# A change to a kernel

A Trainium2 kernel in raw Bass. Each change is traced through the code before it is run; then its result is given, and at the end why.

## The inputs

From the reference program:

~~~python
kernel_name = 'mk_decoder_preln_d4_seqx_r4_b31c81'
~~~

The reference program's inputs, by name, type and shape:

~~~text
x: float32 [16, 100, 256]
ctx_1024: float32 [16, 361, 256]
mask_Bx1x1xS2_bk0: bool [16, 1, 1, 361]
L0_attn_Wq: float32 [512, 256]
L0_attn_Wk: float32 [512, 256]
L0_attn_Wv: float32 [1024, 256]
L0_attn_Wg: float32 [1024, 256]
L0_attn_Wo: float32 [256, 1024]
L0_attn_gn_weight: float32 [1024]
L0_attn_gn_bias: float32 [1024]
L0_xattn_W: float32 [256, 512]
L0_xattn_b: float32 [256]
L0_ffn_Wg: float32 [256, 16]
L0_ffn_bg: float32 [16]
L0_ffn_W1: float32 [16, 256, 1024]
L0_ffn_b1: float32 [16, 1024]
L0_ffn_W2: float32 [16, 1024, 256]
L0_ffn_b2: float32 [16, 256]
L1_attn_W_dq: float32 [128, 256]
L1_attn_W_uq: float32 [256, 128]
L1_attn_W_dkv: float32 [128, 256]
L1_attn_W_uk: float32 [256, 128]
L1_attn_W_uv: float32 [256, 128]
L1_attn_W_o: float32 [256, 256]
L1_xattn_Wq: float32 [256, 1024]
L1_xattn_bq: float32 [1024]
L1_xattn_Wk: float32 [256, 1024]
L1_xattn_bk: float32 [1024]
L1_xattn_Wv: float32 [256, 1024]
L1_xattn_bv: float32 [1024]
L1_xattn_Wo: float32 [1024, 256]
L1_xattn_bo: float32 [256]
L1_ffn_w1: float32 [1024, 256]
L1_ffn_b1: float32 [1024]
L1_ffn_w2: float32 [256, 1024]
L1_ffn_b2: float32 [256]
L2_attn_in_proj_w: float32 [1024, 256]
L2_attn_conv_w: float32 [512, 64, 4]
L2_attn_conv_b: float32 [512]
L2_attn_ln_g: float32 [512]
L2_attn_ln_b: float32 [512]
L2_attn_fc_w: float32 [256, 512]
L2_attn_fc_b: float32 [256]
L2_attn_cproj_w: float32 [512, 256]
L2_attn_cproj_b: float32 [512]
L2_attn_out_w: float32 [256, 512]
L2_xattn_Wq: float32 [256, 256]
L2_xattn_bq: float32 [256]
L2_xattn_Wk: float32 [256, 256]
L2_xattn_bk: float32 [256]
L2_xattn_Wv: float32 [256, 256]
L2_xattn_bv: float32 [256]
L2_xattn_Wo: float32 [256, 256]
L2_xattn_bo: float32 [256]
L2_ffn_ln1_weight: float32 [256]
L2_ffn_ln1_bias: float32 [256]
L2_ffn_ln2_weight: float32 [256]
L2_ffn_ln2_bias: float32 [256]
L2_ffn_qkv_weight: float32 [512, 256]
L2_ffn_proj_weight: float32 [256, 256]
L2_ffn_router_weight: float32 [256, 8]
L2_ffn_moe_w1: float32 [8, 256, 1024]
L2_ffn_moe_w2: float32 [8, 1024, 256]
L3_attn_Wqkv: float32 [256, 768]
L3_attn_bqkv: float32 [768]
L3_attn_Wout: float32 [256, 256]
L3_attn_bout: float32 [256]
L3_attn_rel_emb: float32 [1023, 16]
L3_xattn_Wq: float32 [256, 1024]
L3_xattn_Wk: float32 [256, 1024]
L3_xattn_Wv: float32 [256, 1024]
L3_xattn_Wo: float32 [1024, 256]
L3_ffn_W_r: float32 [256, 256]
L3_ffn_W_k: float32 [256, 256]
L3_ffn_W_v: float32 [256, 256]
L3_ffn_mu_r: float32 [256]
L3_ffn_mu_k: float32 [256]
~~~

## The kernel

This version passes the check below. Parts that the changes do not touch are left out, as marked.

~~~python
from contextlib import ExitStack
import numpy as np
import concourse.bass as bass
import concourse.mybir as mybir
F32 = mybir.dt.float32
BF16 = mybir.dt.bfloat16
F32R = mybir.dt.float32r
U32 = mybir.dt.uint32
U8 = mybir.dt.uint8
ALU = mybir.AluOpType
ACT = mybir.ActivationFunctionType
AX = mybir.AxisListType
B, T, D = 16, 100, 256
S2 = 361
# ... lines 15 to 19 left out
BANK = 512
# ... lines 21 to 23 left out
KC = len(KEY_CHUNKS)
# ... lines 25 to 29 left out
RET_HEADS, RET_D, RET_V = 8, 64, 128
# ... lines 31 to 34 left out
    def tick(self):
        self.n += self.step
        return self.sem
    def at(self, n):
        return self.sem, self.base + n * self.step
# ... lines 40 to 62 left out
    def emptied(self, key, n=1):
        return self.of[key][0].free, self.of[key][2] + n
class Core:
    def __init__(self, nc, A, stack):
# ... lines 67 to 69 left out
        sb = lambda name, shape, dt=F32: stack.enter_context(nc.sbuf_tensor(name, shape, dt))
# ... lines 71 to 107 left out
class Stage:
# ... lines 109 to 140 left out
    def row(self, name, n=T):
        src = self.core.A[name]
        w, ready = self.sb(name, [P, src.shape[1]]), self.loaded()
        self.core.nc.sync.dma_start(w[0:n, :], src.broadcast_to([n, src.shape[1]])).then_inc(ready.tick(), 16)
# ... lines 145 to 194 left out
    def tensor(self, b, turns):
        pass
    def scalar(self, b):
        pass
    def vector(self, b):
        pass
    def gpsimd(self, b):
        pass
# ... lines 203 to 205 left out
    def vector(self, b):
        self.norm.vector_measure(b)
        if b % GB == 1 and b > GB:
            self.vector_transposed(b // GB - 1)
        if b % GB == GB - 1:
            self.norm.vector_group(b // GB)
    def gpsimd(self, b):
        if b % GB == GB - 1:
            self.norm.gpsimd_group(b // GB)
    def scalar(self, b):
        if b % GB == 1 and b > GB:
            self.scalar_transposed(b // GB - 1)
        if b % GB == GB - 1:
            self.norm.scalar_group(b // GB)
    def tensor(self, b, turns):
        if b % GB == 1 and b > GB:
            self.tensor_transpose(b // GB - 1, turns)
# ... lines 223 to 262 left out
    def tensor():
        nc.tensor.wait_ge(*ident_loaded.at(1))
        for b in range(B):
            first.tensor(b, turns)
    def scalar():
        for b in range(B):
            first.scalar(b)
    def vector():
        nc.vector.memset(k.minus_half[:], -0.5).then_inc(half_set.tick(), 1)
        for b in range(B):
            if b % GB == 0:
                nc.vector.wait_ge(*loaded[b // GB].at(1))
            first.vector(b)
    def gpsimd():
        nc.gpsimd.wait_ge(*half_set.at(1))
        for b in range(B):
            first.gpsimd(b)
    sync(), tensor(), scalar(), vector(), gpsimd()
    k.nxt = first
# ... lines 282 to 287 left out
def retention(k):
    nc = k.nc
    pe, act, dve, pool = nc.tensor, nc.scalar, nc.vector, nc.gpsimd
    with k.stage() as s:
        QC, VW = RET_HEADS * RET_D // P, RET_HEADS * RET_V
# ... lines 293 to 306 left out
        small = s.ring("gn_small", 2, [P, RET_HEADS, 9])
# ... lines 308 to 317 left out
        one, two = Turns(k.singles), Turns(k.pairs)
# ... lines 319 to 468 left out
                    dve.tensor_tensor(kept[b % 2][0:T, :, :], two.tile(("scores", b))[0:T, :, 0:QC * T], decay[0:T],
                                      ALU.mult).then_inc(two.free(("scores", b)), 1)
# ... lines 471 to 540 left out
def context_linear(k):
    nc = k.nc
    pe, act, dve, pool = nc.tensor, nc.scalar, nc.vector, nc.gpsimd
    with k.stage() as s:
# ... lines 545 to 551 left out
        one = Turns(k.singles)
# ... lines 553 to 569 left out
        def scalar():
            k.cur.scalar_rest()
            for b in range(B):
                k.nxt.scalar(b)
        def vector():
# ... lines 575 to 581 left out
            dve.tensor_copy(spread[:], mean[:].unsqueeze(2).broadcast_to([P, DC * B, T])).then_inc(spread_done.tick(), 1)
# ... lines 583 to 591 left out
        def gpsimd():
            for b in range(B):
                k.nxt.gpsimd(b)
        sync(), tensor(), scalar(), vector(), gpsimd()
class Router:
# ... lines 597 to 605 left out
        self.rank, self.probs = s.sb("rank", [P, B, E]), s.sb("probs", [P, B, E])
        self.chosen = s.sb("chosen", [P, 2 * B * E], BF16)
        self.small = s.sb("routing_small", [P, 6, B])
# ... lines 609 to 631 left out
    def scalar(self):
        act = self.k.nc.scalar
        act.wait_ge(*self.shifted.at(1))
        act.activation(self.probs[0:T], self.probs[0:T], ACT.Exp).then_inc(self.exp_done.tick(), 1)
# ... lines 636 to 641 left out
    def vector(self, turns):
        k, dve, E, cap, top = self.k, self.k.nc.vector, self.E, self.cap, self.top
        step, small = k.dve_step, self.small
        logits, work, probs = self.logits[0:T], self.work[0:T], self.probs[0:T]
        over = lambda v: v.unsqueeze(2).broadcast_to([T, B, E])
        each = self.iota[0:T, :].unsqueeze(1).broadcast_to([T, B, E])
        top1, total, inverse, best, lost = (small[0:T, i, :] for i in range(5))
        scores = turns.tile("logits")[0:T, 0:B * E].rearrange("p (b e) -> p b e", b=B)
# ... lines 650 to 659 left out
        dve.tensor_tensor(probs, logits, over(top1), ALU.subtract).then_inc(self.shifted.tick(), 1)
        dve.wait_ge(*self.exp_done.at(1))
        dve.tensor_reduce(total, probs, AX.X, ALU.add).then_inc(step.tick(), 1)
        dve.wait_ge(*step.now())
        dve.reciprocal(inverse, total).then_inc(step.tick(), 1)
        dve.wait_ge(*step.now())
        dve.tensor_tensor(probs, probs, over(inverse), ALU.mult).then_inc(step.tick(), 1)
        dve.wait_ge(*step.now())
        dve.wait_ge(*self.iota_loaded.at(1))
        for n in range(top):
# ... lines 670 to 679 left out
            dve.tensor_tensor(work, self.onehot[n][0:T], probs, ALU.mult).then_inc(step.tick(), 1)
# ... lines 681 to 690 left out
        else:
            dve.tensor_tensor(chosen, self.onehot[0][0:T], self.onehot[1][0:T],
                              ALU.add).then_inc(self.chosen_set.tick(), 1)
            dve.tensor_tensor(small[0:T, 4, :], self.gate[0][0:T], self.gate[1][0:T], ALU.add).then_inc(step.tick(), 1)
            dve.wait_ge(*step.now())
            dve.reciprocal(small[0:T, 5, :], small[0:T, 4, :]).then_inc(step.tick(), 1)
# ... lines 697 to 806 left out
        one = Turns(k.singles)
# ... lines 808 to 895 left out
        def gpsimd():
            rows.gpsimd_place(k.xn, lambda b: None)
            rows.gpsimd_fetch()
        tensor(), sync(), scalar(), vector(), gpsimd()
class SelfAttention:
    def __init__(self, k, s, items, width_of, mask=None):
# ... lines 902 to 904 left out
        self.keys, self.probs = s.ring("keys_by_head", 2, [P, HEADS, n]), s.ring("probs", 3, [P, 8, n])
        self.small, self.pT = s.ring("softmax_small", 5, [P, 4, 8]), s.ring("probsT", 2, [P, 8, n])
# ... lines 907 to 912 left out
        self.one, self.two = Turns(k.singles), Turns(k.pairs)
    def steps(self):
        return range(2 * self.items + 4)
    def vector_mask(self):
        k, dve, n = self.k, self.k.nc.vector, self.n
        dve.wait_ge(*self.table_loaded.at(1))
        dve.tensor_copy(self.mask_table[0:n], self.table[0:n, :].unsqueeze(1).broadcast_to([n, 4, n])
                        ).then_inc(self.mask_set.tick(), 1)
        dve.tensor_copy(self.ident[:], k.ident[:]).then_inc(self.mask_set.tick(), 1)
    def tensor_scores(self, step, qT, cols):
# ... lines 923 to 926 left out
        for q in range(2):
            h0, out = 8 * half + 4 * q, bank.t[0:n, q, 0:4 * n].rearrange("p (h s) -> p h s", h=4)
            ins = pe.matmul(out, qT[:, half, cols], self.keys[i % 2][:, h0:h0 + 4, 0:n], start=True,
# ... lines 930 to 935 left out
    def tensor_transposes(self, step):
        pe, n = self.k.nc.tensor, self.width_of(step // 2)
        for q in range(2):
# ... lines 939 to 941 left out
            for h in range(4):
                ins = pe.transpose(bank.t[0:n, h * n:(h + 1) * n], self.probs[step % 3][0:n, 4 * q + h, 0:n],
                                   self.k.ident[0:n, 0:n])
            ins.then_inc(bank.full, 1)
    def tensor_out(self, step, value_of):
# ... lines 947 to 950 left out
        if half == 0:
            pe.wait_ge(*self.one.emptied(("values", i)))
# ... lines 953 to 956 left out
    def scalar_exp(self, step):
        act, n = self.k.nc.scalar, self.width_of(step // 2)
        sm, p = self.small[step % 5], self.probs[step % 3]
        S = self.two.tile(("scores", step))[0:n, :, 0:4 * n].rearrange("p q (h s) -> p q h s", h=4)
# ... lines 961 to 967 left out
    def vector_keys(self, i, kT, cols):
# ... lines 969 to 973 left out
        for c in range(DC):
            dve.tensor_tensor(self.keys[i % 2][:, 8 * c:8 * c + 8, 0:n],
                              kT[:, c, cols].unsqueeze(1).broadcast_to([P, 8, n]),
                              self.head_mask[:].unsqueeze(2).broadcast_to([P, 8, n]),
                              ALU.mult).then_inc(self.keys_done.tick(), 1)
    def vector_max(self, step):
        k, dve, n = self.k, self.k.nc.vector, self.width_of(step // 2)
        sm = self.small[step % 5]
        S = self.two.tile(("scores", step))[0:n, :, 0:4 * n].rearrange("p q (h s) -> p q h s", h=4)
# ... lines 983 to 989 left out
    def vector_transposed(self, step):
        k, dve, n = self.k, self.k.nc.vector, self.width_of(step // 2)
        sm, pT = self.small[step % 5], self.pT[step % 2]
# ... lines 993 to 1002 left out
    def vector_out(self, step, wait_out_used):
        dve, i, half = self.k.nc.vector, step // 2, step % 2
        n, sm, key = self.width_of(step // 2), self.small[step % 5], ("out", step)
# ... lines 1006 to 1009 left out
        dve.tensor_tensor(self.out[i % 3][0:n, half * P:(half + 1) * P].rearrange("p (h d) -> p h d", h=8),
                          self.one.tile(key)[0:n, 0:P].rearrange("p (h d) -> p h d", h=8),
                          sm[0:n, 3, :].unsqueeze(2).broadcast_to([n, 8, 16]),
                          ALU.mult).then_inc(self.one.free(key), 1)
def latent_attention(k):
    nc = k.nc
    pe, act, dve, pool = nc.tensor, nc.scalar, nc.vector, nc.gpsimd
    with k.stage() as s:
# ... lines 1018 to 1027 left out
        values = s.ring("values", 3, [P, D])
        att = SelfAttention(k, s, B, lambda i: T, "causal")
        x_added = s.flag("x_added")
        one = att.one
        cols = lambda b: slice(b * T, (b + 1) * T)
        def tensor():
# ... lines 1034 to 1067 left out
            for n in att.steps():
                if n < 2 * B:
                    b = n // 2
                    if n % 2 == 0:
                        bank = one.claim(pe, ("values", b))
# ... lines 1073 to 1079 left out
                if 2 <= n < 2 * B + 2:
                    att.tensor_out(n - 2, lambda b, h: values[b % 3][0:T, h * 16:(h + 1) * 16])
                if 1 <= n < 2 * B + 1:
                    att.tensor_transposes(n - 1)
        def scalar():
# ... lines 1085 to 1094 left out
            for n in att.steps():
                if n < 2 * B:
                    b = n // 2
                    if n % 2 == 0:
                        act.wait_ge(*one.full(("values", b)))
                        if b >= 3:
                            act.wait_ge(*one.full(("out", 2 * b - 5)))
                        act.activation(values[b % 3][0:T, :], one.tile(("values", b))[0:T, 0:D],
                                       ACT.Copy).then_inc(one.free(("values", b)), 1)
# ... lines 1104 to 1137 left out
        def gpsimd():
            for b in range(B):
                k.nxt.gpsimd(b)
        tensor(), scalar(), vector(), gpsimd()
def cross_attention(k, tag, hd, biased, masked):
# ... lines 1143 to 1145 left out
    FEAT = HEADS * hd
    FC, per = FEAT // P, P // hd
    QC, UNITS, W = min(4, FC), HEADS // 2, 64
    N, QUNITS = B * UNITS, QC * per // 2
    pieces = [(kc, lo) for kc in range(KC) for lo in range(0, FEAT, BANK)]
    with k.stage() as s:
# ... lines 1152 to 1154 left out
        if biased:
# ... lines 1156 to 1159 left out
            q_plain = s.ring("queries", 2, [P, QC, T])
# ... lines 1161 to 1163 left out
        kT, v = s.ring("kT", 4, [P, 2, S2 + 1], F32R), s.ring("values", 2, [P, KC, FEAT])
        probs, pT = s.ring("probs", 3, [P, 2, S2]), s.ring("probsT", 2, [P, KC, 2, T])
        small, o = s.ring("softmax_small", 5, [P, 4, 2]), s.ring("heads_out", 2, [P, FEAT])
# ... lines 1167 to 1181 left out
        one, two = Turns(k.singles), Turns(k.pairs)
# ... lines 1183 to 1202 left out
        def ahead(n, queries, keys, values, context):
            (qb, m0), (kb, m), (vb, i), cb = q_at(n), k_at(n), v_at(n), context_at(n)
            if 0 <= qb < B:
                queries(qb, m0)
            if 0 <= kb < B:
                keys(kb, m)
            if 0 <= vb < B:
                values(vb, *pieces[i], i)
            if 0 <= cb < B:
                context(cb)
# ... lines 1213 to 1216 left out
        def sync():
# ... lines 1218 to 1220 left out
            for b in range(B):
# ... lines 1222 to 1224 left out
                if masked:
                    if b >= 2:
                        sp.wait_ge(*hide_done.at(b - 1))
                    sp.dma_start(mask[b % 2][0:T, :], k.A["mask"][0:1, b * S2:(b + 1) * S2].broadcast_to([T, S2])
                                 ).then_inc(mask_loaded[b % 2].tick(), 16)
        def tensor():
            def context(b, c, lo, n):
                return [parts[b % 2][:, i, c, lo:lo + n] for i in range(2)]
            def queries(b, m0):
# ... lines 1234 to 1243 left out
            def keys(b, m):
# ... lines 1245 to 1248 left out
                gemm(pe, bank.t[:, 0:S2 + 1],
                     split_pairs([([w[:, c, m * P:(m + 1) * P] for w in wk], context(b, c, 0, S2 + 1))
                                  for c in range(DC)])).then_inc(bank.full, 1)
            def values(b, kc, lo, i):
                (k0, kn), n = KEY_CHUNKS[kc], min(BANK, FEAT - lo)
                bank = one.claim(pe, ("v", b, i))
                if (b, i) == (0, 0):
                    pe.wait_ge(*w_lo.at(2))
                if i == 0:
                    pe.wait_ge(*ctx_lo.at(b + 1))
                gemm(pe, bank.t[0:kn, 0:n], split_pairs([(context(b, c, k0, kn), [w[:, c, lo:lo + n] for w in wv])
                                                         for c in range(DC)])).then_inc(bank.full, 1)
# ... lines 1261 to 1281 left out
            def transposes(n):
                for half, kcs in enumerate((range(KC - 1), range(KC - 1, KC))):
                    bank = one.claim(pe, ("pT", n, half))
                    if half == 0:
                        pe.wait_ge(*exp_done(n))
                    for j, kc in enumerate(kcs):
                        k0, kn = KEY_CHUNKS[kc]
                        for i in range(2):
                            ins = pe.transpose(bank.t[0:kn, (2 * j + i) * T:(2 * j + i + 1) * T],
                                               probs[n % 3][0:T, i, k0:k0 + kn], k.ident[0:T, 0:T])
                    ins.then_inc(bank.full, 1)
            def heads(n):
                b, u = n // UNITS, n % UNITS
                bank = one.claim(pe, ("heads", n))
# ... lines 1296 to 1305 left out
            def heads_transposed(b):
                pe.wait_ge(*one.emptied(("heads", (b + 1) * UNITS - 1)))
# ... lines 1308 to 1313 left out
            def out(b):
                bank = one.claim(pe, ("out", b))
                for c0, cn in head_pieces(b):
                    pe.wait_ge(*one.emptied(("oT", b, c0)))
                if b == 0:
                    pe.wait_ge(*wo_loaded.at(1))
                gemm(pe, bank.t[0:T, 0:D], [(oT[b % 2][:, c, :], wo[:, c, :]) for c in range(FC)]).then_inc(bank.full, 1)
            k.cur.tensor_rest(one)
            for n in range(-UNITS, N + 5):
                if 0 <= n < N:
# ... lines 1324 to 1330 left out
                if 0 <= n - 2 < N:
                    heads(n - 2)
                if 0 <= n - 1 < N:
                    transposes(n - 1)
                if n < N:
                    ahead(n, queries, keys, values, lambda b: None)
        def scalar():
            def context(b):
# ... lines 1339 to 1342 left out
            def queries(b, m0):
# ... lines 1344 to 1362 left out
            def keys(b, m):
# ... lines 1364 to 1374 left out
            def values(b, kc, lo, i):
                if biased:
                    return
                (k0, kn), n = KEY_CHUNKS[kc], min(BANK, FEAT - lo)
                act.wait_ge(*one.full(("v", b, i)))
                if i == 0 and b >= 2:
                    act.wait_ge(*one.full(("heads", (b - 1) * UNITS - 1)))
                if i == 0 and b < 2:
                    act.wait_ge(*w_lo.at(2))
                act.activation(v[b % 2][0:kn, kc, lo:lo + n], one.tile(("v", b, i))[0:kn, 0:n],
                               ACT.Copy).then_inc(one.free(("v", b, i)), 1)
            def exponents(n):
                sm, p = small[n % 5], probs[n % 3]
                source, done = (p[0:T], exp_count.tick()) if masked else (two.tile(("scores", n))[0:T, :, 0:S2],
                                                                          two.free(("scores", n)))
                act.wait_ge(*(two.emptied(("scores", n)) if masked else max_done.at(n + 1)))
                if n >= 3 and not masked:
                    act.wait_ge(*one.full(("pT", n - 3, 1)))
                for i in range(2):
                    ins = act.activation(p[0:T, i, :], source[:, i, :], ACT.Exp, bias=sm[0:T, 1, i:i + 1],
                                         scale=-1.0 if masked else scale, accum_out=sm[0:T, 2, i:i + 1])
                ins.then_inc(done, 1)
# ... lines 1397 to 1409 left out
            context(0)
            k.cur.scalar_rest()
            for n in range(-UNITS, N + 5):
                if 0 <= n < N:
                    exponents(n)
# ... lines 1415 to 1418 left out
                if n < N:
                    ahead(n, queries, keys, values, context)
        def vector():
            def context(b):
# ... lines 1423 to 1431 left out
            def queries(b, m0):
                turn, key = q_turn(b, m0), ("q", b, m0)
                src = one.tile(key)[:, 0:QC * T].rearrange("p (m t) -> p m t", m=QC)
                if biased:
# ... lines 1436 to 1441 left out
                    dve.tensor_tensor(qp[:], src, bq[:, m0:m0 + QC].unsqueeze(2).broadcast_to([P, QC, T]),
                                      ALU.add).then_inc(one.free(key), 1)
                    src = qp[:]
                if per > 2:
# ... lines 1446 to 1453 left out
                    for c in range(QC):
                        dve.tensor_tensor(q[turn % 2][:, 0, per * c:per * (c + 1), :],
                                          qs[:, 0, c, :].bitcast(F32).unsqueeze(1).broadcast_to([P, per, T]),
                                          head_mask[:].unsqueeze(2).broadcast_to([P, per, T]),
# ... lines 1458 to 1468 left out
            def keys(b, m):
# ... lines 1470 to 1478 left out
            def values(b, kc, lo, i):
# ... lines 1480 to 1483 left out
                if i == 0 and b >= 2:
                    dve.wait_ge(*one.full(("heads", (b - 1) * UNITS - 1)))
# ... lines 1486 to 1490 left out
            def maxima(n):
                sm, p, S, b = small[n % 5], probs[n % 3], two.tile(("scores", n)), n // UNITS
                dve.wait_ge(*two.full(("scores", n)))
                if n >= 5:
                    dve.wait_ge(*one.emptied(("heads", n - 5)))
# ... lines 1496 to 1508 left out
            def transposed(n):
                sm = small[n % 5]
# ... lines 1511 to 1513 left out
                if n >= 2:
                    dve.wait_ge(*one.full(("heads", n - 2)))
# ... lines 1516 to 1521 left out
            def heads(n, recip_at):
                b, u, sm, key = n // UNITS, n % UNITS, small[n % 5], ("heads", n)
                first, width = 2 * u * hd % W, W + (hd if W > hd else 0)
                dve.wait_ge(*one.full(key))
                dve.wait_ge(*recip_at)
                if u == 0 and b >= 2:
                    c0, cn = head_pieces(b)[-1]
                    dve.wait_ge(*one.full(("oT", b - 2, c0)))
                dve.tensor_tensor(o[b % 2][0:T, 2 * u * hd:2 * (u + 1) * hd].rearrange("p (i d) -> p i d", i=2),
                                  one.tile(key)[0:T, first:first + 2 * width].rearrange("p (i d) -> p i d", i=2)[:, :, 0:hd],
                                  sm[0:T, 3, :].unsqueeze(2).broadcast_to([T, 2, hd]), ALU.mult).then_inc(one.free(key), 1)
# ... lines 1533 to 1542 left out
            def out(b):
                key = ("out", b)
                if biased:
                    if b == 0:
                        dve.wait_ge(*bo_loaded.at(1))
                    dve.tensor_tensor(k.x[0:T, b, :], k.x[0:T, b, :], bo[0:T, :], ALU.add).then_inc(bo_added.tick(), 1)
                    dve.wait_ge(*bo_added.at(b + 1))
                dve.wait_ge(*one.full(key))
                dve.tensor_tensor(k.x[0:T, b, :], k.x[0:T, b, :], one.tile(key)[0:T, 0:D],
                                  ALU.add).then_inc(one.free(key), 1)
# ... lines 1553 to 1560 left out
            context(0)
            k.cur.vector_rest()
            recip_at = {}
            for n in range(-UNITS, N + 5):
                if 0 <= n < N:
                    maxima(n)
# ... lines 1567 to 1574 left out
                if 0 <= n - 2 < N:
                    heads(n - 2, recip_at[n - 2])
                if 0 <= n - 1 < N:
                    recip_at[n - 1] = transposed(n - 1)
                if n < N:
                    ahead(n, queries, keys, values, context)
        def gpsimd():
            def queries(b, m0):
# ... lines 1583 to 1588 left out
                for c in range(QC):
                    pool.tensor_tensor(q[turn % 2][:, 1, per * c:per * (c + 1), :],
                                       q_parts[turn % 2][:, 1, c, :].bitcast(F32).unsqueeze(1).broadcast_to([P, per, T]),
                                       head_mask[:].unsqueeze(2).broadcast_to([P, per, T]),
                                       ALU.mult).then_inc(q_by_pool.tick(), 1)
            for n in range(-UNITS, N + 5):
                if n >= 5 and (n - 5) % UNITS == UNITS - 1:
                    k.nxt.gpsimd((n - 5) // UNITS)
                if per > 2 and n < N and 0 <= q_at(n)[0] < B:
                    queries(*q_at(n))
        tensor(), sync(), scalar(), vector(), gpsimd()
def wide_attention(k, tag, biased, masked):
    nc = k.nc
    pe, act, dve, pool, sp = nc.tensor, nc.scalar, nc.vector, nc.gpsimd, nc.sync
    HD, FEAT, FC, SCALE = 64, HEADS * 64, HEADS // 2, 0.125
    UNITS = FC
    N, QRING, KRING = B * UNITS, 10, 4
    PIECES = [(kc, lo) for kc in range(KC) for lo in range(0, FEAT, BANK)]
    with k.stage() as s:
# ... lines 1608 to 1618 left out
        v = s.ring("values", 2, [P, KC, FEAT])
        probs, pT = s.ring("probs", 4, [P, 2, S2]), s.ring("probsT", 2, [P, KC, 2, T])
        small, oT = s.ring("softmax_small", 5, [P, 4, 2]), s.ring("heads_outT", 2, [P, FC, T])
# ... lines 1622 to 1626 left out
                                                          "context_lo_done"))
        k_hi, q_hi, pad_set = s.flag("k_hi_done"), s.flag("q_hi_done"), s.flag("context_pad_set")
        hide_done, max_done, exps_done = s.flag("hide_done"), s.flag("neg_max_done"), s.flag("exp_done")
        inverse_done, normalised, bo_added = s.flag("inverse_done"), s.flag("probs_normalised"), s.flag("bo_added")
        one, two = Turns(k.singles), Turns(k.pairs)
        def exp_done(n):
# ... lines 1633 to 1638 stand in the diff
                queries((n + 4) // UNITS // GB, (n + 4) % UNITS)
            if 0 <= n + 3 < N:
                keys((n + 3) // UNITS, (n + 3) % UNITS)
            if 0 <= r - 1 < len(PIECES) and b + 1 < B:
                values(b + 1, *PIECES[r - 1], r - 1)
            if r == 5 and b + 2 < B:
                context(b + 2)
        def sync():
            for i, n in enumerate(("_Wk", "_Wv")):
                sp.dma_start(v[i][:, 0:DC, :], k.A[tag + n].rearrange("(c p) n -> p c n", p=P)
                             ).then_inc(whole_loaded[i].tick(), 16)
            for b in range(B):
                if b >= 1:
                    sp.wait_ge(*ctx_lo.at(b))
                sp.dma_start(ctx[:], k.A["ctxT"][b]).then_inc(ctx_loaded.tick(), 16)
                if masked:
                    if b >= 2:
                        sp.wait_ge(*hide_done.at(b - 1))
                    sp.dma_start(mask[b % 2][0:T, :], k.A["mask"][0:1, b * S2:(b + 1) * S2].broadcast_to([T, S2])
                                 ).then_inc(mask_loaded[b % 2].tick(), 16)
        def tensor():
            def context(b, c, lo, n):
                return [parts[b % 2][:, i, c, lo:lo + n] for i in range(2)]
            def queries(g, m):
# ... lines 1663 to 1668 left out
            def keys(b, m):
                bank = one.claim(pe, ("k", b, m))
                gemm(pe, bank.t[:, 0:S2 + 1],
                     split_pairs([([w[:, c, m * P:(m + 1) * P] for w in wk], context(b, c, 0, S2 + 1))
                                  for c in range(DC)])).then_inc(bank.full, 1)
            def values(b, kc, lo, i):
                k0, kn = KEY_CHUNKS[kc]
                bank = one.claim(pe, ("v", b, i))
                if i == 0:
                    pe.wait_ge(*ctx_lo.at(b + 1))
                gemm(pe, bank.t[0:kn, :], split_pairs([(context(b, c, k0, kn), [w[:, c, lo:lo + BANK] for w in wv])
                                                       for c in range(DC)])).then_inc(bank.full, 1)
# ... lines 1681 to 1693 left out
            def transposes(n):
                for half, kcs in enumerate((range(KC - 1), range(KC - 1, KC))):
                    bank = one.claim(pe, ("pT", n, half))
                    if half == 0:
                        pe.wait_ge(*normalised.at(n + 1))
                    for j, kc in enumerate(kcs):
                        k0, kn = KEY_CHUNKS[kc]
                        for i in range(2):
                            ins = pe.transpose(bank.t[0:kn, (2 * j + i) * T:(2 * j + i + 1) * T],
                                               probs[n % 4][0:T, i, k0:k0 + kn], k.ident[0:T, 0:T])
                    ins.then_inc(bank.full, 1)
            def heads(n):
                b, u = n // UNITS, n % UNITS
                bank = one.claim(pe, ("heads", n))
                for half in range(2):
                    pe.wait_ge(*one.emptied(("pT", n, half)))
                if u == 0:
                    for i in range(len(PIECES)):
# ... lines 1712 to 1718 left out
            def out(b):
                bank = one.claim(pe, ("out", b))
                pe.wait_ge(*one.emptied(("heads", (b + 1) * UNITS - 1)))
                if b == 0:
                    pe.wait_ge(*wo_loaded.at(1))
                gemm(pe, bank.t[0:T, 0:D], [(oT[b % 2][:, c, :], wo[:, c, :]) for c in range(FC)]).then_inc(bank.full, 1)
            k.cur.tensor_rest(one)
# ... lines 1726 to 1743 stand in the diff
                if b >= 2:
                    act.wait_ge(*one.full(("k", b - 2, FC - 1)))
                act.activation(parts[b % 2][:, 0, :, 0:S2], ctx[:], ACT.Copy).then_inc(ctx_hi.tick(), 1)
            def queries(g, m):
                turn, src = g * FC + m, one.tile(("q", g, m))[:, 0:GC]
# ... lines 1749 to 1758 left out
            def keys(b, m):
# ... lines 1760 to 1770 left out
            def values(b, kc, lo, i):
# ... lines 1772 to 1775 left out
                if i == 0 and b >= 2:
                    act.wait_ge(*one.full(("heads", (b - 1) * UNITS - 1)))
# ... lines 1778 to 1781 left out
            def exponents(n):
                sm, p = small[n % 5], probs[n % 4]
# ... lines 1784 to 1787 left out
                    source, done = two.tile(("scores", n))[0:T, :, 0:S2], two.free(("scores", n))
# ... lines 1789 to 1795 left out
            def transposed(n):
                key, kn = ("pT", n, 1), KEY_CHUNKS[KC - 1][1]
                act.wait_ge(*one.full(key))
                if n >= 2:
                    act.wait_ge(*one.full(("heads", n - 2)))
                act.activation(pT[n % 2][0:kn, KC - 1], one.tile(key)[0:kn, 0:2 * T].rearrange("p (i t) -> p i t", t=T),
                               ACT.Copy).then_inc(one.free(key), 1)
            for i, (hi, lo) in enumerate((wk, wv)):
                act.wait_ge(*whole_loaded[i].at(1))
# ... lines 1805 to 1818 stand in the diff
                dve.tensor_tensor(parts[b % 2][:, 1, :, 0:S2], ctx[:], parts[b % 2][:, 0, :, 0:S2].bitcast(F32),
                                  ALU.subtract).then_inc(ctx_lo.tick(), 1)
                if masked:
                    dve.wait_ge(*mask_loaded[b % 2].at(b // 2 + 1))
                    if b >= 3:
                        dve.wait_ge(*two.emptied(("scores", (b - 2) * UNITS - 1)))
                    dve.tensor_scalar(hide[b % 3][0:T, :], mask[b % 2][0:T, :], MASKED, None,
                                      ALU.mult).then_inc(hide_done.tick(), 1)
            def queries(g, m):
# ... lines 1828 to 1834 left out
            def keys(b, m):
# ... lines 1836 to 1844 left out
            def values(b, kc, lo, i):
# ... lines 1846 to 1849 left out
                if i == 0 and b >= 2:
                    dve.wait_ge(*one.full(("heads", (b - 1) * UNITS - 1)))
# ... lines 1852 to 1856 left out
            def maxima(n):
                sm, p, S, b = small[n % 5], probs[n % 4], two.tile(("scores", n)), n // UNITS
                dve.wait_ge(*two.full(("scores", n)))
                if n >= 5:
                    dve.wait_ge(*normalised.at(n - 4))
# ... lines 1862 to 1874 left out
            def inverse(n):
                sm = small[n % 5]
                dve.wait_ge(*exp_done(n))
                dve.reciprocal(sm[0:T, 3, :], sm[0:T, 2, :]).then_inc(inverse_done.tick(), 1)
            def transposed(n):
                if n >= 2:
                    dve.wait_ge(*one.full(("heads", n - 2)))
                key, kn = ("pT", n, 0), KEY_CHUNKS[0][1]
                dve.wait_ge(*one.full(key))
                dve.tensor_copy(pT[n % 2][0:kn, 0:KC - 1], one.tile(key)[0:kn, 0:2 * (KC - 1) * T]
                                .rearrange("p (c i t) -> p c i t", i=2, t=T)).then_inc(one.free(key), 1)
            def heads(n):
                b, u, key = n // UNITS, n % UNITS, ("heads", n)
                dve.wait_ge(*one.full(key))
                if u == 0 and b >= 2:
                    dve.wait_ge(*one.full(("out", b - 2)))
                dve.tensor_copy(oT[b % 2][:, u, :], one.tile(key)[:, 0:T]).then_inc(one.free(key), 1)
            def out(b):
                key = ("out", b)
                if biased:
                    if b == 0:
                        dve.wait_ge(*bo_loaded.at(1))
                    dve.tensor_tensor(k.x[0:T, b, :], k.x[0:T, b, :], bo[0:T, :], ALU.add).then_inc(bo_added.tick(), 1)
                    dve.wait_ge(*bo_added.at(b + 1))
                dve.wait_ge(*one.full(key))
                dve.tensor_tensor(k.x[0:T, b, :], k.x[0:T, b, :], one.tile(key)[0:T, 0:D],
                                  ALU.add).then_inc(one.free(key), 1)
            for i, (hi, lo) in enumerate((wk, wv)):
                dve.wait_ge(*w_hi.at(i + 1))
                dve.tensor_tensor(lo[:], v[i][:, 0:DC, :], hi[:].bitcast(F32), ALU.subtract).then_inc(w_lo.tick(), 1)
            for tile in parts:
# ... lines 1906 to 1936 stand in the diff
    pe, act, dve, pool = nc.tensor, nc.scalar, nc.vector, nc.gpsimd
    HC, HALF = 1024 // P, 1024 // P // 2
    group = lambda g: slice(g * GC, (g + 1) * GC)
    with k.stage() as s:
        w1, w1_loaded = s.weight("L1_w1T")
# ... lines 1942 to 1948 left out
        small, peaks = s.sb("scales", [P, 24]), s.sb("peaks", [P, NG * HC])
# ... lines 1950 to 1954 left out
        one = Turns(k.singles)
# ... lines 1956 to 1971 left out
        def quantize(turn, dst, src, n, col):
            if turn > 4:
                dve.wait_ge(*rounded(turn - 4))
            dve.tensor_scalar(scratch[turn % 4][:, 0:n], src, small[:, col + 1:col + 2], ROUND, ALU.mult,
# ... lines 1976 to 2002 left out
        def scalar():
# ... lines 2004 to 2014 left out
            for g in range(NG):
                for m in range(HC):
                    key = ("h", g, m)
                    act.wait_ge(*one.full(key))
                    act.activation(h[:, m, group(g)], one.tile(key)[:, 0:GC], ACT.Gelu, bias=small[:, 8 + m:9 + m],
                                   scale=small[:, 6:7]).then_inc(one.free(key), 1)
# ... lines 2021 to 2027 left out
        def vector():
# ... lines 2029 to 2031 left out
            def scale_of(n, col, turn):
                dve.wait_ge(*peak_done.now())
                dve.tensor_reduce(small[:, col:col + 1], peaks[:, 0:n], AX.X, ALU.max).then_inc(peak_done.tick(), 1)
                dve.wait_ge(*peak_shared.at(turn))
                dve.tensor_scalar(small[:, col:col + 1], small[:, col + 1:col + 2], 1e-6, 1.0 / QUANT, ALU.max,
                                  ALU.mult).then_inc(k.dve_step.tick(), 1)
                dve.wait_ge(*k.dve_step.now())
                dve.reciprocal(small[:, col + 1:col + 2], small[:, col:col + 1]).then_inc(scale_done.tick(), 1)
# ... lines 2040 to 2057 left out
            dve.tensor_tensor(small[:, 6:7], small[:, 0:1], small[:, 4:5], ALU.mult).then_inc(k.dve_step.tick(), 1)
            dve.wait_ge(*k.dve_step.now())
            dve.wait_ge(*b1_loaded.at(1))
            dve.tensor_scalar(small[:, 8:16], b1[:], small[:, 6:7], None, ALU.mult).then_inc(h_scaled.tick(), 1)
# ... lines 2062 to 2075 left out
            dve.tensor_tensor(small[:, 18:19], small[:, 2:3], small[:, 16:17], ALU.mult).then_inc(k.dve_step.tick(), 1)
            dve.wait_ge(*k.dve_step.now())
            dve.wait_ge(*b2_loaded.at(1))
            for b in range(B):
# ... lines 2080 to 2088 left out
                dve.scalar_tensor_tensor(out=k.x[0:T, b, :], in0=product[b % 2][0:T, :], scalar=small[0:T, 18:19],
# ... lines 2090 to 2092 left out
        def gpsimd():
            def share(n, col, peaks_before, turn):
                pool.wait_ge(*peak_done.at(peaks_before + 1))
                pool.partition_all_reduce(small[:, col + 1:col + 2], small[:, col:col + 1], P,
                                          bass.bass_isa.ReduceOp.max).then_inc(peak_shared.tick(), 1)
            share(NG, 4, NG, 1)
            share(DC, 0, NG + 1 + DC, 2)
            share(2, 2, NG + DC + 2 + 2, 3)
            share(NG * HC, 16, NG + DC + 2 + 3 + NG * HC, 4)
            for b in range(B):
                k.nxt.gpsimd(b)
        tensor(), scalar(), vector(), gpsimd()
def gated_conv(k):
# ... lines 2106 to 2109 left out
    with k.stage() as s:
# ... lines 2111 to 2124 left out
        one = Turns(k.singles)
# ... lines 2126 to 2237 left out
        def vector():
# ... lines 2239 to 2252 left out
            def norm(g):
                for m in range(IC):
                    dve.wait_ge(*one.emptied(("conv", g, m)))
                over = lambda key: one.tile(key)[:, 0:GC].unsqueeze(1).broadcast_to([P, IC, GC])
# ... lines 2257 to 2268 left out
                dve.tensor_copy(r[:, GB:].rearrange("p (j m) -> p j m", j=GB),
                                r[:, 0:GB].unsqueeze(2).broadcast_to([T, GB, P])).then_inc(rstd_spread.tick(), 1)
# ... lines 2271 to 2281 left out
            def out(g):
                for j in range(GB):
                    b, key = g * GB + j, ("out", g * GB + j)
                    dve.wait_ge(*one.full(key))
                    dve.tensor_tensor(k.x[0:T, b, :], k.x[0:T, b, :], one.tile(key)[0:T, 0:D],
                                      ALU.add).then_inc(one.free(key), 1)
                    dve.wait_ge(*one.emptied(key))
                    k.nxt.vector(b)
# ... lines 2290 to 2303 left out
        def gpsimd():
            for n in range(NG + 3):
                if 0 <= n - 3 < NG:
                    for j in range(GB):
                        k.nxt.gpsimd((n - 3) * GB + j)
                if 0 <= n - 1 < NG:
                    g, r = n - 1, rstd[(n - 1) % 2][0:T, 0:GB]
                    pool.wait_ge(*one.emptied(("var", g)))
                    pool.tensor_tensor(r, r, k.minus_half[0:T, 0:GB], ALU.pow).then_inc(rstd_done.tick(), 1)
        tensor(), scalar(), vector(), gpsimd()
def relative_attention(k):
    nc = k.nc
    pe, act, dve, pool = nc.tensor, nc.scalar, nc.vector, nc.gpsimd
    with k.stage() as s:
# ... lines 2318 to 2325 left out
        values, oT = s.ring("values", 3, [P, D]), s.ring("outT", 2, [P, DC, T])
        att = SelfAttention(k, s, B, lambda i: T)
        bo_added = s.flag("bo_added")
        one = att.one
        cols = lambda b: slice(b * T, (b + 1) * T)
        def tensor():
# ... lines 2332 to 2342 left out
            for n in range(2 * B + 5):
                if n < 2 * B:
                    b = n // 2
                    if n % 2 == 0:
                        bank = one.claim(pe, ("values", b))
# ... lines 2348 to 2372 left out
                if 2 <= n < 2 * B + 2:
                    att.tensor_out(n - 2, lambda b, h: values[b % 3][0:T, h * 16:(h + 1) * 16])
# ... lines 2375 to 2399 left out
        def vector():
# ... lines 2401 to 2404 left out
            for g in range(NG):
                for m in range(DC, 2 * DC):
                    key = ("qk", g, m)
                    dve.wait_ge(*one.full(key))
                    dve.scalar_tensor_tensor(out=by_seq(qkT[:, m, g * GC:(g + 1) * GC]),
                                             in0=by_seq(one.tile(key)[:, 0:GC]), scalar=bqk[:, m:m + 1],
                                             in1=rel[:].unsqueeze(1).broadcast_to([P, GB, T]), op0=ALU.add,
# ... lines 2412 to 2416 left out
            for n in range(2 * B + 5):
                if n < 2 * B:
                    b = n // 2
                    if n % 2 == 0:
                        dve.wait_ge(*one.full(("values", b)))
                        if b >= 3:
                            dve.wait_ge(*one.full(("out", 2 * b - 5)))
                        dve.tensor_tensor(values[b % 3][0:T, :], one.tile(("values", b))[0:T, 0:D], bv[0:T, :],
                                          ALU.add).then_inc(one.free(("values", b)), 1)
# ... lines 2426 to 2449 left out
        def gpsimd():
            for b in range(B):
                k.nxt.gpsimd(b)
# ... lines 2453 to 2467 left out
        one = Turns(k.singles)
# ... lines 2469 to 2539 left out
def moe_transformer(k):
# ... lines 2541 to 2543 left out
    with k.stage() as s:
# ... lines 2545 to 2551 left out
        values = s.ring("values", 3, [P, P])
# ... lines 2553 to 2555 left out
        one = att.one
# ... lines 2557 to 2561 left out
        def tensor():
# ... lines 2563 to 2584 left out
            for n in att.steps():
                i = n // 2
                if n < 2 * TILES:
                    if n % 2 == 0:
                        bank = one.claim(pe, ("values", i))
# ... lines 2590 to 2604 left out
                if 2 <= n < 2 * TILES + 2:
                    att.tensor_out(n - 2, lambda i, h: values[i % 3][0:width(i), (h // 2) * 16:(h // 2 + 1) * 16])
# ... lines 2607 to 2615 left out
        def scalar():
# ... lines 2617 to 2633 left out
            for n in att.steps():
                i = n // 2
                if n < 2 * TILES:
                    if n % 2 == 0:
                        act.wait_ge(*one.full(("values", i)))
                        if i >= 3:
                            act.wait_ge(*one.full(("out", 2 * i - 5)))
                        act.activation(values[i % 3][0:width(i), :], one.tile(("values", i))[0:width(i), 0:P],
                                       ACT.Copy).then_inc(one.free(("values", i)), 1)
# ... lines 2643 to 2680 left out
        def gpsimd():
            for g in range(NG):
                norm1.gpsimd_group(g)
# ... lines 2684 to 2702 left out
        one = Turns(k.singles)
# ... lines 2704 to 2746 left out
            def transposes(e):
                for c in range(DC):
                    bank = one.claim(pe, ("xT", e, c))
                    if c == 0:
                        pe.wait_ge(*x_loaded[e % 2].at(e // 2 + 1))
                    for a in range(L2_TILES):
                        ins = pe.transpose(bank.t[:, a * n_rows:(a + 1) * n_rows],
                                           xin[e % 2][0:n_rows, a, c * P:(c + 1) * P], k.ident[0:n_rows, 0:n_rows])
                    ins.then_inc(bank.full, 1)
# ... lines 2756 to 2789 left out
            def transposed(e):
                for c in range(DC):
                    act.wait_ge(*one.full(("xT", e, c)))
                    if e >= 1 and c == 0:
                        act.wait_ge(*one.full(("h", e - 1, HC - 1)))
                    act.activation(xT[:, 0, c, :], one.tile(("xT", e, c))[:, 0:cap], ACT.Copy).then_inc(xT_hi.tick(), 1)
                act.wait_ge(*w1_loaded[e % 2].at(e // 2 + 1))
                act.activation(w1_parts[:, 0], w1[e % 2][:], ACT.Copy).then_inc(w1_hi.tick(), 1)
# ... lines 2798 to 2830 left out
            def transposed(e):
                for c in range(DC):
                    key = ("xT", e, c)
                    dve.wait_ge(*xT_hi.at(e * DC + c + 1))
                    dve.tensor_tensor(xT[:, 1, c, :], one.tile(key)[:, 0:cap], xT[:, 0, c, :].bitcast(F32),
                                      ALU.subtract).then_inc(one.free(key), 1)
                dve.wait_ge(*w1_hi.at(e + 1))
                dve.tensor_tensor(w1_parts[:, 1], w1[e % 2][:], w1_parts[:, 0].bitcast(F32), ALU.subtract
                                  ).then_inc(w1_lo.tick(), 1)
# ... lines 2840 to 2868 left out
        def gpsimd():
            for g in range(NG):
                norm2.gpsimd_group(g)
            pool.wait_ge(*ln2_loaded.at(1))
            for b in range(B):
                pool.wait_ge(*norm2.normed(b))
                pool.tensor_tensor(normed[0:T, b, :], normed[0:T, b, :], ln2[0:T, 0:D], ALU.mult
                                   ).then_inc(scaled.tick(), 1)
            rows.gpsimd_place(normed, lambda b: pool.wait_ge(*rows_done.at(b + 1)))
            rows.gpsimd_fetch()
# ... lines 2879 to 2907 left out
def shape_constants():
    f = np.float32
    inv = (f(1.0) / f(10000.0) ** (np.arange(0, RET_D, 2, dtype=f) / f(RET_D))).astype(f)
# ... lines 2911 to 3002 left out
~~~

## The check

Each version is built for the chip and then run in the instruction-level simulator with its race detector on. The run must end, and the outputs must be finite and agree with the reference within bounds. A version can fail by a data race, a semaphore race, a deadlock, NaN or inf, wrong values, a read of memory that it has not written, or a refusal by the build. The simulator fills memory that was never written with NaN and refuses most reads of bytes that still belong to an earlier tile. The race detector takes semaphore waits and drains, with what follows from them, as order. Queue order serves between TensorE's matmuls and transposes, except in the row-tile case below; on another engine it does not order a compute instruction's write after an earlier compute instruction's read, whatever the distance. It also counts as data races, when nothing orders them, two engines on one PSUM bank and 32-partition quadrant, reads included; two matmuls from different row tiles of one tiling mode into one bank and quadrant; and two Pool instructions in which different Q7 cores both read or both write the same 16 partitions, the cores being counted from each operand's start partition. A wait on an engine's compute instruction covers its earlier compute instructions. Most reads of SBUF or PSUM bytes last written under another tensor's name are refused, padding included.

## Change 1, to the kernel above

~~~diff
--- before.py
+++ after.py
@@ -1633,6 +1633,8 @@
             return exps_done.at(n + 1) if masked else two.emptied(("scores", n))
         def q_last(turn):
             return (turn // FC * GB + GB - 1) * UNITS + turn % FC
+        def last_of(n):
+            return n // UNITS if 0 <= n < N and n % UNITS == UNITS - 1 else -1
         def ahead(n, queries, keys, values, context):
             b, r = n // UNITS, n % UNITS
             if (n + 4) % (GB * UNITS) < UNITS and n + 4 < N:
@@ -1726,18 +1728,22 @@
             pe.wait_ge(*wq_loaded.at(1))
             pe.wait_ge(*w_lo.at(2))
             pe.wait_ge(*pad_set.at(2))
-            for n in range(-UNITS, N + 5):
-                if 0 <= n < N:
-                    scores(n)
-                if n >= 5 and (n - 5) % UNITS == UNITS - 1:
-                    k.nxt.tensor((n - 5) // UNITS, one)
-                if n >= 4 and (n - 4) % UNITS == UNITS - 1:
-                    out((n - 4) // UNITS)
-                if 0 <= n - 3 < N:
-                    heads(n - 3)
-                if 0 <= n - 2 < N:
-                    transposes(n - 2)
-                ahead(n, queries, keys, values, lambda b: None)
+            for n in range(-UNITS, N + 6, 2):
+                for i in range(2):
+                    if 0 <= n < N:
+                        scores(n + i)
+                for i in range(2):
+                    if 0 <= n - 4 < N:
+                        heads(n - 4 + i)
+                if last_of(n - 5) >= 0:
+                    k.nxt.tensor(last_of(n - 5), one)
+                for i in range(2):
+                    ahead(n + i, queries, keys, values, lambda b: None)
+                if last_of(n - 3) >= 0:
+                    out(last_of(n - 3))
+                for i in range(2):
+                    if 0 <= n - 2 < N:
+                        transposes(n - 2 + i)
         def scalar():
             def context(b):
                 act.wait_ge(*ctx_loaded.at(b + 1))
@@ -1805,14 +1811,16 @@
                 act.activation(hi[:], v[i][:, 0:DC, :], ACT.Copy).then_inc(w_hi.tick(), 1)
             context(0)
             k.cur.scalar_rest()
-            for n in range(-UNITS, N + 5):
-                if 0 <= n < N:
-                    exponents(n)
-                if n >= 5 and (n - 5) % UNITS == UNITS - 1:
-                    k.nxt.scalar((n - 5) // UNITS)
-                if 0 <= n - 2 < N:
-                    transposed(n - 2)
-                ahead(n, queries, keys, values, context)
+            for n in range(-UNITS, N + 6, 2):
+                for i in range(2):
+                    if 0 <= n < N:
+                        exponents(n + i)
+                    if i == 0 and last_of(n - 5) >= 0:
+                        k.nxt.scalar(last_of(n - 5))
+                    ahead(n + i, queries, keys, values, context)
+                for i in range(2):
+                    if 0 <= n - 2 < N:
+                        transposed(n - 2 + i)
         def vector():
             def context(b):
                 dve.wait_ge(*ctx_hi.at(b + 1))
@@ -1906,31 +1914,36 @@
                 dve.memset(tile[:, :, :, S2:].bitcast(F32), 0.0).then_inc(pad_set.tick(), 1)
             context(0)
             k.cur.vector_rest()
-            for n in range(-UNITS, N + 5):
-                if 0 <= n < N:
-                    maxima(n)
-                if n >= 5 and (n - 5) % UNITS == UNITS - 1:
-                    b = (n - 5) // UNITS
-                    dve.wait_ge(*one.emptied(("out", b)))
-                    k.nxt.vector(b)
-                if n >= 4 and (n - 4) % UNITS == UNITS - 1:
-                    out((n - 4) // UNITS)
-                if 0 <= n - 3 < N:
-                    heads(n - 3)
-                if 0 <= n - 2 < N:
-                    transposed(n - 2)
-                if 0 <= n - 1 < N:
-                    inverse(n - 1)
-                ahead(n, queries, keys, values, context)
+            for n in range(-UNITS, N + 6, 2):
+                for i in range(2):
+                    if 0 <= n < N:
+                        maxima(n + i)
+                for i in range(2):
+                    if 0 <= n - 4 < N:
+                        heads(n - 4 + i)
+                if last_of(n - 5) >= 0:
+                    dve.wait_ge(*one.emptied(("out", last_of(n - 5))))
+                    k.nxt.vector(last_of(n - 5))
+                for i in range(2):
+                    ahead(n + i, queries, keys, values, context)
+                for i in range(2):
+                    if 0 <= n < N:
+                        inverse(n + i)
+                if last_of(n - 3) >= 0:
+                    out(last_of(n - 3))
+                for i in range(2):
+                    if 0 <= n - 2 < N:
+                        transposed(n - 2 + i)
         def gpsimd():
-            for n in range(N + 4):
-                if n >= 4 and (n - 4) % UNITS == UNITS - 1:
-                    k.nxt.gpsimd((n - 4) // UNITS)
-                if n < N:
-                    p = probs[n % 4][0:T]
-                    pool.wait_ge(*inverse_done.at(n + 1))
-                    pool.tensor_tensor(p, p, small[n % 5][0:T, 3, :].unsqueeze(2).broadcast_to([T, 2, S2]),
-                                       ALU.mult).then_inc(normalised.tick(), 1)
+            for n in range(0, N + 6, 2):
+                if last_of(n - 5) >= 0:
+                    k.nxt.gpsimd(last_of(n - 5))
+                for i in range(2):
+                    if n < N:
+                        p, inv = probs[(n + i) % 4][0:T], small[(n + i) % 5][0:T, 3, :]
+                        pool.wait_ge(*inverse_done.at(n + i + 1))
+                        pool.tensor_tensor(p, p, inv.unsqueeze(2).broadcast_to([T, 2, S2]), ALU.mult
+                                           ).then_inc(normalised.tick(), 1)
         tensor(), sync(), scalar(), vector(), gpsimd()
 def quantized_ffn(k):
     nc = k.nc
~~~

### Trace

1. Hunks, in order.
   - Hunk 1 adds `last_of(n)`, which returns the sequence whose last unit is n, else -1. Index arithmetic only.
   - Hunk 2 (PE) steps n by 2. The order becomes scores of n and n+1, heads of n-4 and n-3, `k.nxt.tensor`, two `ahead`, `out`, then transposes of n-2 and n-1. It touches the claim order in `one`.
   - Hunk 3 (ACT) makes the order exponents(n), nxt, ahead(n), exponents(n+1), ahead(n+1), then `transposed` of n-2 and n-1. It touches probs, `v`, kT, `pT` and the frees of `one`.
   - Hunk 4 (DVE and Pool) makes DVE maxima×2, heads×2, nxt, ahead×2, inverse×2, out, transposed×2. Pool normalises in pairs and calls `k.nxt.gpsimd` at `last_of(n - 5)`.

2. Trip counts. The `SelfAttention` code handles two halves of eight heads (`[n, 8, 16]`), so HEADS is 16. Hence `UNITS = FC` = 8 and N = 16·8 = 128. `range(-8, 134, 2)` runs from -8 to 132.
   - Scores reach 126 and 127 at n=126. Transposes reach 126 and 127 at n=128. Heads reach 126 and 127 at n=130.
   - `last_of(n - 3)` gives 0 at n=10 and 15 at n=130. `last_of(n - 5)` gives 0 at n=12 and 15 at n=132.
   - Pool's range(0, 134, 2) also reaches n=132.
   No unit or sequence is skipped or repeated, so hunk 1 closes.

3. Do the scores and the small and probs rings keep up? `maxima(n)` has `if n >= 5: dve.wait_ge(*normalised.at(n - 4))`, which covers unit n-5, the previous holder of `small[n % 5]`. At n=8, maxima(8) needs normalisation of unit 3 and maxima(9) that of unit 4. DVE issued inverse(4) in iteration 4, and Pool multiplies unit 4 in its iteration 4, so this makes progress. The prior holders of `probs[n % 4]` are units 4 and 5, whose transposes PE issues in iteration 6, before scores(8). The rest of the probs waits are in lines left out. Nothing printed stalls here.

4. Do the key and query rings keep up? At n=8, ahead(8) makes keys of unit 11 and ahead(9) those of unit 12. With `KRING` 4 their slots were last read by scores(7) and scores(8), both already issued by PE. Scores(10) and scores(11) in the next iteration use keys from ahead(7) and ahead(8). This is consistent. For queries, turn t replaces t-10, and `q_last` of that turn is unit 32g+m-10 for m of 2 or more. The work is issued at 32g+m-4, so the unit's scores are already issued.

5. Does `pT` (ring of 2) order correctly? `transposed(n)` waits `one.full(("heads", n - 2))` when n ≥ 2. At iteration 8 the units are 6 and 7, so it waits heads(4) and heads(5). PE issues exactly these at n=8 through `heads(n - 4 + i)`, before its transposes. Taken alone, that wait closes.

6. Does the value ring (`s.ring("values", 2, ...)`) keep up? In `ahead`: `if 0 <= r - 1 < len(PIECES) and b + 1 < B: values(b + 1, *PIECES[r - 1], r - 1)`. At n+i = 9, b = 1 and r = 1, so the call is values(2, ..., i=0). Both ACT and DVE print `if i == 0 and b >= 2:` followed by a wait on `one.full(("heads", (b - 1) * UNITS - 1))`. With b=2 this is heads(7), the last reader of v[0]. Call 9 belongs to iteration 8, as its second `ahead`.

7. Who produces heads(7)? PE runs `heads(n - 4 + i)`, so heads(7) comes at n=10, i=1. In `heads`, PE waits `for half in range(2): pe.wait_ge(*one.emptied(("pT", n, half)))`, that is, ("pT", 7, 0) and ("pT", 7, 1).
   - ("pT", 7, 1) is freed by ACT: `act.activation(pT[n % 2][0:kn, KC - 1], ...).then_inc(one.free(key), 1)` in `transposed(7)`.
   - ("pT", 7, 0) is freed by DVE in its own `transposed(7)`.

8. When do these frees occur? On ACT, `transposed(n - 2 + i)` equals 7 at n=8, i=1, after both `ahead` calls of the same iteration. On DVE, transposed(7) is likewise in the last loop of iteration 8, after both `ahead` calls. So the engine that waits for heads(7) inside values(2, ..., 0) cannot reach the `transposed(7)` which lets heads(7) run. For ACT the cycle is: values wait → PE heads(7) → emptied(("pT", 7, 1)) → ACT transposed(7) → queued behind the values wait. DVE has the same cycle through half 0. The Trainium skill says the ScalarE and VectorE queues are strict FIFO, so the later copy cannot overtake the wait.

9. Could the left-out lines prevent it? Lines 1772-1775 and 1846-1849 open the two `values` bodies and may send a piece to one engine only. Piece 0 must still be copied out to free its bank, and both printed bodies carry the i == 0 wait. Whichever engine copies it has one half of pT(7) behind the wait. The result does not depend on the bank count or on `masked`.

10. Did the earlier order escape? At n=9 the old loops ran `transposed(n - 2)`, that is transposed(7), before `ahead(9)` on both ACT and DVE. PE issued heads(7) at n=10 through `heads(n - 3)`. The wait was satisfiable there. The change moves `transposed` after `ahead`, so the difference is real.

11. Does anything fail earlier? For b=0 the call is values(1, ...), and `b >= 2` is false, so iteration 0 passes. `context(2)` at call 5 waits ("k", 0, 7) on ACT. Those keys come from ahead(4), the first call of that iteration, so this closes. The first `out(0)` is at n=10 and the first `k.nxt` at n=12, both beyond the stall.

12. Remaining places. Later sequences repeat the cycle: values(b+1) at call 8b+1 waits heads(8b-1), which needs transposed(8b-1) from behind it. DVE's out and nxt order closes on `dve.wait_ge(*one.emptied(("out", last_of(n - 5))))`, since DVE runs out two units earlier. Pool needs inverse(n) and inverse(n+1), which DVE issues after its `ahead`, so Pool stalls behind the blocked engine as well.

13. Weighing. No printed access before iteration 8 is left unordered by the new sequence. The cycle at values(2), piece 0, is fixed by program order on in-order queues and arises on every schedule. The forecast is that the run stops with ACT or DVE waiting for heads(7) and PE waiting for pT(7) to be emptied.

Verdict before the run: it deadlocks (chance of passing: 3 in 100).

### Result

The version deadlocked.

~~~text
DeadlockException: Deadlock detected!
simulate(): machine quiescent with 24 timeline(s) still parked — deadlock:
  core 0 I-12882: parked on SemWait { wait: SyncWait { sync_type: semaphore, id: 186, ant_name: Some("context_lo_done"), wait_mode: sem_ge_imm, wait_value: Some(4), wait_reg: None }, receive_overhead_ns: 0 }
  core 0 I-13045: parked on SemWait { wait: SyncWait { sync_type: semaphore, id: 106, ant_name: Some("bank1_full"), wait_mode: sem_ge_imm, wait_value: Some(153), wait_reg: None }, receive_overhead_ns: 4 }
  core 0 I-14412: parked on SemWait { wait: SyncWait { sync_type: semaphore, id: 110, ant_name: Some("bank3_full"), wait_mode: sem_ge_imm, wait_value: Some(151), wait_reg: None }, receive_overhead_ns: 7 }
  core 0 I-16579: parked on SemWait { wait: SyncWait { sync_type: semaphore, id: 192, ant_name: Some("inverse_done"), wait_mode: sem_ge_imm, wait_value: Some(9), wait_reg: None }, receive_overhead_ns: 35 }
[cut]
~~~

## Trying a fix

Step 8 found this cycle at values(2), piece 0. SP's "context_lo_done" 4 means context(3), call 13, is unreached; Pool's "inverse_done" 9 is inverse(8), queued behind DVE's `ahead`. The "bank1_full" 153 and "bank3_full" 151 waits are likely DVE's or ACT's; the message is cut.

~~~diff
--- before.py
+++ after.py
@@ -1642,6 +1642,6 @@
             if 0 <= n + 3 < N:
                 keys((n + 3) // UNITS, (n + 3) % UNITS)
-            if 0 <= r - 1 < len(PIECES) and b + 1 < B:
-                values(b + 1, *PIECES[r - 1], r - 1)
+            if 0 <= r - 2 < len(PIECES) and b + 1 < B:
+                values(b + 1, *PIECES[r - 2], r - 2)
             if r == 5 and b + 2 < B:
                 context(b + 2)
~~~

Piece 0 of values(b + 1) moves to call 8b+2. By then ACT and DVE have issued transposed(8b-1), and PE issues heads(8b-1) before that `ahead`. KC is 3, so six pieces fill r = 2 to 7 and end well before heads(8b+8). They still precede keys(b + 1, 7), which guards the context parts. The shifted bank turns and left-out waits are the remaining risk, and a small one. Chance of passing: 89 in 100.

The patched version passed the check.

The passing run confirms that the one-call shift removes the cycle; the patched version was not run on a chip. The patch cures the fault and keeps all the paired loops. It gives up one call of lead, since piece 5 now falls on the last call of the previous sequence. "KC is 3" rests on left-out lines, but 361 keys on 128 partitions need three chunks, and `2 * (KC - 1) * T` columns in a bank of 512 allow no more.

## Why change 1 failed

A wait closes only if the work that it needs does not stand behind it on the same in-order engine. This follows from the program order of the code and from the Trainium skill's FIFO queues. One missing free is enough to hold PE, whichever engine copies piece 0. Before the change, `transposed(n - 2)` stood ahead of `ahead` in each one-unit iteration. A chip would hang too, because the ScalarE and VectorE queues are strict FIFO.

The trace in hindsight. The forecast was right, by the real cause. Steps 6 to 8 decided it, and they hold. Step 13 was wrong about where PE stops: PE issues heads(6) before heads(7), and the `transposed(6)` copies that heads(6) needs also stand behind the same `ahead` calls, so PE stops at heads(6) or earlier and never reaches its wait for pT(7) in `heads`. Step 9 rested on left-out lines: which engine copies piece 0 is unprinted, and the two parked bank waits differ (`bank1_full` 153, `bank3_full` 151), so they do not show both engines on heads(7). The result does settle that `inverse(8)` never completed, and it fits context(3), at call 13, never having run. Step 4's 32 units per query group took the unprinted `GB` as 4.

To carry over. When a software pipeline is regrouped from one unit per iteration to two, recheck each wait inside a prefetch call: the work it needs must not depend on a step that the same in-order engine now issues after that wait, in that iteration or a later one.
